# A change to a kernel

A Trainium2 kernel in raw Bass. Each change is traced through the code before it is run; then its result is given, and at the end why.

## The inputs

The reference program's inputs, by name, type and shape:

~~~text
x: float32 [6250, 256]
src: int32 [100000]
dst: int32 [100000]
edge_attr_3: float32 [100000, 3]
L0_gnn_W: float32 [256, 256]
L0_gnn_a_src: float32 [8, 32]
L0_gnn_a_dst: float32 [8, 32]
L0_gnn_edge_W: float32 [256, 3]
L0_gnn_edge_b: float32 [256]
L0_gnn_bias: float32 [256]
L0_mix_w_norm1: float32 [256]
L0_mix_w_qkv: float32 [256, 768]
L0_mix_w_out: float32 [256, 256]
L0_mix_b_out: float32 [256]
L0_mix_w_norm2: float32 [256]
L0_ffn_Wg: float32 [8, 256]
L0_ffn_bg: float32 [8]
L0_ffn_W1: float32 [8, 1024, 256]
L0_ffn_b1: float32 [8, 1024]
L0_ffn_W2: float32 [8, 256, 1024]
L0_ffn_b2: float32 [8, 256]
~~~

## The kernel

This version passes the check below. Parts that the changes do not touch are left out, as marked.

~~~python
from contextlib import ExitStack
import numpy as np
import concourse.bass as bass
from concourse import mybir
ALU = mybir.AluOpType
ACT = mybir.ActivationFunctionType
AX = mybir.AxisListType
F32 = mybir.dt.float32
BF16 = mybir.dt.bfloat16
I32 = mybir.dt.int32
P = 128
D = 256
KC = D // P
HEADS = 8
HD = D // HEADS
N = 6250
NT = 50
NP = NT * P
LAST = N // P
LAST_ROWS = N - LAST * P
HC = D + 2 * HEADS
HW = HD + 1
HX = HEADS * HW
QC = 3 * D
COL_V, COL_QK, WALL = HC, HC + D, HC + D + 2 * D
E = 100000
ET = 784
NS = 440
SG = 4
# ... lines 30 to 37 stand in the diff
RMS_EPS = 1e-6
ATT_EPS = 1e-6
# ... lines 40 to 55 left out
    def sem(name):
        made.append(ctx.enter_context(nc.semaphore(name)))
        return made[-1]
    clear_after(nc, ctx, made)
    return sem
def gather_semaphores(c, n):
    return [c.gathered.pop() for _ in range(n)]
# ... lines 63 to 80 left out
def fold_weights(nc, c, W, WT, a_src, a_dst, w_norm1, w_qkv, wall, x, x_all, stats):
    with ExitStack() as ctx:
        sb = lambda name, shape, dt=F32: ctx.enter_context(nc.sbuf_tensor(name, shape, dt))
        sem = semaphores(nc, ctx)
        w_rows = sb("w_rows", [P, KC, D])
        att = sb("att", [P, KC, 2 * HEADS])
        norm1 = sb("norm1", [P, KC])
        CH = 5
        CT = NT // CH
        x_in = [sem(f"x_in{n}") for n in range(CH)]
        weights_in, att_zero, att_in, folded, scaled = (
            sem("weights_in"), sem("att_zero"), sem("att_in"), sem("folded"), sem("scaled"))
# ... lines 93 to 140 left out
def wait_apart(eng, sem, value, passed):
    eng.wait_ge(sem, value)
    if not isinstance(value, int):
        eng.sem_inc(passed, 1)
def again(t, k):
    return not isinstance(t, int) or t >= k
def pipeline(eng, n, stages, unroll=2, straight=0):
    stages = [(*stage, n)[:3] for stage in stages]
    far, near = (pick(lag for lag, _, _ in stages) for pick in (max, min))
    def turn(T, r, j):
        for lag, fn, tiles in stages:
            t = T - lag if isinstance(T, int) else T + (r - lag)
            if not isinstance(T, int) or 0 <= t < tiles:
                fn(t, (r - lag) % unroll, j + (r - lag) // unroll)
    first = -(-max(far + 4, straight) // unroll) * unroll
    end = min(tiles + min(lag, 0) for lag, _, tiles in stages) // unroll * unroll
    for T in range(min(near, 0), first):
        turn(T, T % unroll, T // unroll)
    with eng.Fori(first // unroll, end // unroll) as j:
        for r in range(unroll):
            turn(j * unroll, r, j)
    for T in range(end, max(lag + tiles for lag, _, tiles in stages)):
        turn(T, T % unroll, T // unroll)
# ... lines 164 to 171 left out
    done(V.scalar_tensor_tensor(out=var[:], in0=var[:], scalar=1.0 / D, in1=half[:], op0=ALU.mult, op1=ALU.add))
def row_norms(nc, c, stats, mean, rstd, ms):
    with ExitStack() as ctx:
        sb = lambda name, shape, dt=F32: ctx.enter_context(nc.sbuf_tensor(name, shape, dt))
        sem = semaphores(nc, ctx)
# ... lines 177 to 180 left out
        def _(dve):
# ... lines 182 to 190 left out
            V.tensor_scalar(ms[:], ms[:], RMS_EPS, None, ALU.add)
        @block.gpsimd
        def _(pool):
# ... lines 194 to 200 stand in the diff
        R = 4
        xn, xT = sb("xn", [P, R, D]), sb("xT", [P, R, D])
        hrow, rest = sb("hrow", [P, R, HC]), sb("rest", [P, 2, HX])
# ... lines 204 to 208 left out
        h_out = [sem(f"h_out{s}") for s in range(R)]
# ... lines 210 to 215 left out
        def _(sp):
            def store_xn(t, s, i):
                sp.wait_ge(xn_ready, t + 1)
                sp.dma_start(xntab[bass.ds(t * P, P), :], xn[:, s, :]).then_inc(xn_out[s], 16)
            def store_xT(t, s, i):
                sp.wait_ge(xT_ready, t + 1)
                sp.dma_start(xTtab[bass.ds(t * P, P), :], xT[:, s, :]).then_inc(xT_out[s], 16)
# ... lines 223 to 231 stand in the diff
                sp.wait_ge(xn_out[s], 16 * uses)
                sp.wait_ge(xT_out[s], 16 * uses)
                sp.wait_ge(h_out[s], 32 * uses)
        @block.vector
        def _(dve):
            def normalise(t, s, i):
# ... lines 238 to 240 left out
                nc.vector.tensor_scalar(xn[:, s, :], at(x_all, t).rearrange("p o n -> p (o n)"),
                                        at(mean, t), at(rstd, t), ALU.subtract, ALU.mult).then_inc(xn_ready, 1)
# ... lines 243 to 269 left out
        def _(act):
# ... lines 271 to 276 left out
            def copy_h(t, s, i):
# ... lines 278 to 281 left out
                nc.scalar.copy(hrow[:, s, :], h_ps[s % 2]).then_inc(hrow_ready, 1)
            pipeline(act, NT, [(1, copy_xT), (2, copy_h)], R)
        @block.gpsimd
        def _(pool):
            def rest_of_first(t, s, i):
# ... lines 287 to 289 left out
                nc.gpsimd.tensor_tensor(rest[:, s % 2, :], hrow[:, s, 0:HX], part(t, 0), ALU.subtract
                                        ).then_inc(rest_ready, 1)
            def third_part(t, s, i):
# ... lines 293 to 309 stand in the diff
        v = sb("v", [P, R, KC, P + 1])
# ... lines 311 to 322 left out
        def _(sp):
            def load(t, s, i):
                if again(t, R):
                    sp.wait_ge(proj_made, t - R + 1)
                sp.dma_start(xT[:, s, :], xTtab[bass.ds(t * P, P), :]).then_inc(xT_in[s], 16)
            def store(t, s, i):
                sp.wait_ge(qk_ready, t + 1)
                sp.dma_start(qtab[bass.ds(t * P, P), :], qk[:, s, 0:D]).then_inc(q_out[s], 16)
            pipeline(sp, NT, [(0, load), (3, store)], R)
            for s in range(R):
                sp.wait_ge(q_out[s], 16 * len(range(s, NT, R)))
# ... lines 334 to 342 stand in the diff
            dve.wait_ge(r1_ready, 1)
            def negative_part(t, s, i):
# ... lines 345 to 347 left out
                nc.vector.tensor_copy(scale[:, s % 2:s % 2 + 1], r1[:, bass.ds(t, 1)]).then_inc(scale_ready, 1)
# ... lines 349 to 402 left out
        sb = lambda name, shape, dt=F32: ctx.enter_context(nc.sbuf_tensor(name, shape, dt))
        sem = semaphores(nc, ctx)
# ... lines 405 to 448 left out
def plan_steps(nc, c, dst_t, src_t, attr_t, edge_w, wparts, dl, src, keys, blocks, block_row,
               attr_parts, dlrows):
    with ExitStack() as ctx:
        sb = lambda name, shape, dt=F32: ctx.enter_context(nc.sbuf_tensor(name, shape, dt))
        sem = semaphores(nc, ctx)
# ... lines 454 to 620 left out
        def _(pe):
# ... lines 622 to 625 left out
            for g in range(SG):
                if g >= 2:
                    pe.wait_ge(taken, g - 1)
                for j, field in enumerate((dst_f, src_f, own)):
                    for e in range(2):
                        last = nc.tensor.transpose(c.ps[1 + 3 * (g % 2) + j][:, e * P:(e + 1) * P],
                                                   field[:, 2 * g + e, :], c.ident[:])
                last.then_inc(turned, 1)
def load_blocks(nc, eng, block_row, q):
# ... lines 635 to 666 stand in the diff
                for j in range(3):
                    sp.dma_start(att[12 * j:12 * j + 12, s, :],
                                 attr_parts[:, bass.ds(q * QUAD, QUAD), :].rearrange("c p e -> c (p e)")
# ... lines 670 to 696 stand in the diff
                for k in range(QUAD):
                    u, b = q * QUAD + k, k % 2
                    if again(u, 2):
                        pe.wait_ge(enc_ready, u - 1)
                    for e in range(2):
                        last = nc.tensor.matmul(enc_ps[b][:, e, :], att[:, s, (2 * k + e) * P:(2 * k + e + 1) * P],
                                                wparts[:], start=True, stop=True)
                    last.then_inc(enc_made, 1)
                    if again(u, 2):
                        pe.wait_ge(prod_ready, u - 1)
                    for e in range(2):
                        for j in range(3):
                            last = nc.tensor.matmul(hdst_ps[b][:, e, :], onehotT[:, s, 2 * k + e, :],
# ... lines 710 to 716 stand in the diff
                for k in range(QUAD):
                    u, b = q * QUAD + k, k % 2
                    act.wait_ge(enc_made, u + 1)
# ... lines 720 to 729 stand in the diff
                    dve.wait_ge(hdst_made, QUAD * (q - 1))
                V.tensor_scalar(onehotT[:, s % 2, :, :].rearrange("p k e -> p (k e)"), dl_all[:, s % 2, :], c.lane[:],
                                None, ALU.is_equal).then_inc(onehotT_ready, 1)
            def score(q, s, i):
                for k in range(QUAD + 1):
                    if k < QUAD:
                        u, b = q * QUAD + k, k % 2
                        dve.wait_ge(enc_ready, u + 1)
# ... lines 738 to 740 left out
                        V.tensor_tensor(prod[:, b], hdst_ps[b], enc[:, b], ALU.mult).then_inc(prod_ready, 1)
                    if k > 0:
                        u, b = q * QUAD + k - 1, (k - 1) % 2
                        dve.wait_ge(prod_ready, u + 1)
                        V.tensor_reduce(red[:, s % 2, 2 * k - 2:2 * k, :],
                                        prod[:, b].rearrange("p e (h d) -> p e h d", h=HEADS), AX.X, ALU.add
# ... lines 747 to 761 stand in the diff
FAR = 1e30
assert RC * RANGES == 2 * NS
def softmax_numerators(nc, c, keys, alpha, a, key, cross, xs):
    with ExitStack() as ctx:
        sb = lambda name, shape, dt=F32: ctx.enter_context(nc.sbuf_tensor(name, shape, dt))
        sem = semaphores(nc, ctx)
# ... lines 768 to 841 left out
        def _(dve):
# ... lines 843 to 863 left out
            for d in range(2):
# ... lines 865 to 880 left out
                dve.sem_inc(wants_dma, 1)
                dve.wait_ge(dma, 32 + 64 + 64 * d)
                done(V.tensor_tensor_scan(out, cuts, vals, carry[:, d:d + 1], ALU.add, ALU.max))
# ... lines 884 to 1072 stand in the diff
                if again(q, R):
# ... lines 1074 to 1092 stand in the diff
TOPK = 2
MT = (TOPK * N + EXPERTS * (P - 1)) // P
BW = HIDDEN + D
def finish_nodes(nc, c, acc, ytab, x1tab, gate_w, gate_b, biases, scores, bias_parts, w2t, w2, w2_in):
    with ExitStack() as ctx:
        sb = lambda name, shape, dt=F32: ctx.enter_context(nc.sbuf_tensor(name, shape, dt))
        sem = semaphores(nc, ctx)
        R = 4
        gw, gb = sb("gw", [P, KC, EXPERTS]), sb("gb", [P, EXPERTS])
        bias, bias_rest = sb("bias", [EXPERTS, BW]), sb("bias_rest", [EXPERTS, BW])
        bias16 = sb("bias16", [EXPERTS, 3, BW], BF16)
        y = sb("y7", [P, R, D])
        den, rec = sb("den7", [P, NN, HEADS]), sb("rec7", [P, NN, HEADS])
        stats = sb("stats7", [P, NN, 6])
        half, mean, var, rstd = (sb(n, [P, NN]) for n in ("half7", "mean7", "var7", "rstd7"))
# ... lines 1108 to 1118 left out
        heads = lambda ap: ap.rearrange("p (h d) -> p h d", h=HEADS)
# ... lines 1120 to 1218 left out
        sb = lambda name, shape, dt=F32: ctx.enter_context(nc.sbuf_tensor(name, shape, dt))
        sem = semaphores(nc, ctx)
# ... lines 1221 to 1226 left out
        both = sb("both", [P, NN, EXPERTS])
        both16, before = sb("both16", [P, NN * EXPERTS], BF16), sb("before", [P, P], BF16)
# ... lines 1229 to 1233 left out
        tile_id, passed = sb("tile_id", [P, MT]), sb("passed", [P, MT, EXPERTS])
# ... lines 1235 to 1327 left out
        sb = lambda name, shape, dt=F32: ctx.enter_context(nc.sbuf_tensor(name, shape, dt))
        sem = semaphores(nc, ctx)
        bias = sb("bias_rows", [3, EXPERTS, BW], BF16)
        ones16 = sb("ones3", [3, P], BF16)
        R = 4
# ... lines 1333 to 1336 left out
        x_in = [sem(f"x9_in{s}") for s in range(R)]
        y_out = [sem(f"y9_out{s}") for s in range(R)]
        xT_made, xT_ready, h_made, h_ready = sem("x9T_made"), sem("x9T_ready"), sem("h9_made"), sem("h9_ready")
        hT_made, hT_ready, y_made, y_ready = sem("h9T_made"), sem("h9T_ready"), sem("y9_made"), sem("y9_ready")
# ... lines 1341 to 1440 left out
        sb = lambda name, shape, dt=F32: ctx.enter_context(nc.sbuf_tensor(name, shape, dt))
        sem = semaphores(nc, ctx)
        R = 3
# ... lines 1444 to 1449 left out
        rows = lambda t: P if t < LAST else LAST_ROWS
# ... lines 1451 to 1488 left out
def build(nc, io):
    with ExitStack() as ctx:
        sb = lambda name, shape, dt=F32: ctx.enter_context(nc.sbuf_tensor(name, shape, dt))
        dram = lambda name, shape, dt=F32: nc.dram_tensor(name, shape, dt, kind="Internal").ap()
        c = Shared()
        c.banks = ctx.enter_context(nc.psum_tensor("banks", [P, 8, 512], F32))
        c.ps = [c.banks[:, b, :] for b in range(8)]
        c.ident = sb("ident", [P, P])
# ... lines 1497 to 1506 stand in the diff
        build_constants(nc, c)
        block_row = sb("block_row", [1, SG * P], I32)
# ... lines 1509 to 1511 left out
        hparts = big[:].rearrange("p (t j n) -> p t j n", t=NT, j=3)
        big32 = big[:].bitcast(F32)
        acc = big32[:, 0:NT * HX].rearrange("p (t n) -> p t n", t=NT)
        w1 = big32[:, 0:EXPERTS * KC * HIDDEN].rearrange("p (e c n) -> p e c n", e=EXPERTS, c=KC)
        blocks = dram("blocks", [1, SG * P], I32)
        attr_parts = dram("attr_parts", [12, SG * P, 2 * P], BF16)
        dlrows = dram("dlrows", [SG * P // QUAD, TILES * P], BF16)
        xs, ys = dram("xs", [MT * P, D]), dram("ys", [MT * P, D])
        with ExitStack() as edge_ctx:
            sb = lambda name, shape, dt=F32: edge_ctx.enter_context(nc.sbuf_tensor(name, shape, dt))
            dl, src, keys = sb("dl", [P, NS, 2]), sb("src", [P, NS, 2], I32), sb("keys", [P, NS, 2])
            wparts = sb("wparts", [36, HX], BF16)
            plan_steps(nc, c, io["dst"], io["src"], io["attr"], io["edge_w"], wparts, dl, src, keys, blocks,
                       block_row, attr_parts, dlrows)
            wall, ms = sb("wall", [P, KC, WALL]), sb("ms", [P, NT])
            with ExitStack() as node_ctx:
                nb = lambda name, shape: node_ctx.enter_context(nc.sbuf_tensor(name, shape, F32))
                x_all = nb("x_all", [P, NT, D])
                stats = nb("stats", [P, NT, 6])
                mean, rstd = nb("mean", [P, NT]), nb("rstd", [P, NT])
# ... lines 1532 to 1547 stand in the diff
            with nc.sbuf_tensor("scores", [P, NN, EXPERTS], F32) as scores:
                finish_nodes(nc, c, acc, ytab, x1tab, io["gate_w"], io["gate_b"], io["biases"], scores, bias_parts,
# ... lines 1550 to 1588 left out
    io = {n[3:]: nc.dram_tensor(n, a.shape, mybir.dt.from_np(a.dtype), kind="ExternalInput").ap()
          for n, a in arrays.items()}
# ... lines 1591 to 1594 left out
~~~

## The check

Each version is built for the chip and then run in the instruction-level simulator with its race detector on. The run must end, and the outputs must be finite and agree with the reference within bounds. A version can fail by a data race, a semaphore race, a deadlock, NaN or inf, wrong values, a read of memory that it has not written, or a refusal by the build. The simulator fills memory that was never written with NaN and refuses most reads of bytes that still belong to an earlier tile.

## Change 1, to the kernel above

~~~diff
--- before.py
+++ after.py
@@ -30,8 +30,9 @@
 QUAD = 4
 TILES = 2 * QUAD
 NQ = NS // QUAD
-EARLY = 20
-assert NS % QUAD == 0 and NQ % 2 == 0 and EARLY % 2 == 0
+EARLY = 12
+RING = 4
+assert NS % QUAD == 0 and NQ % 2 == 0 and EARLY % RING == 0
 assert (ET - 2) * P >= E
 assert 2 * NS >= (-(-E // P) + (NT - 2) + (NT - 1)) and NS <= SG * P
 LN_EPS = 1e-5
@@ -194,7 +195,7 @@
             pool.wait_ge(var_ready, 1)
             nc.gpsimd.tensor_tensor(rstd[:], half[:], c.minus_half[:].broadcast_to([P, NT]), ALU.pow
                                     ).then_inc(rstd_ready, 1)
-def project_graph(nc, c, x_all, mean, rstd, wall, hparts, htab, stab, xTtab, xntab):
+def project_graph(nc, c, x_all, mean, rstd, wall, hparts, htab, xTtab, xntab):
     with ExitStack() as ctx:
         sb = lambda name, shape, dt=F32: ctx.enter_context(nc.sbuf_tensor(name, shape, dt))
         sem = semaphores(nc, ctx)
@@ -223,9 +224,9 @@
             def store_h(t, s, i):
                 rows = bass.ds(t * P, P)
                 sp.wait_ge(hrow_ready, t + 1)
-                sp.dma_start(htab[rows, :].rearrange("p (h d) -> p h d", h=HEADS),
+                sp.dma_start(htab[rows, 0:D].rearrange("p (h d) -> p h d", h=HEADS),
                              hrow[:, s, 0:HX].rearrange("p (h d) -> p h d", h=HEADS)[:, :, 0:HD]).then_inc(h_out[s], 16)
-                sp.dma_start(stab[rows, :], hrow[:, s, HX:HC]).then_inc(h_out[s], 16)
+                sp.dma_start(htab[rows, D:HX], hrow[:, s, HX:HC]).then_inc(h_out[s], 16)
             pipeline(sp, NT, [(0, store_xn), (1, store_xT), (2, store_h)], R)
             for s in range(R):
                 uses = len(range(s, NT, R))
@@ -293,17 +294,17 @@
                 pool.wait_ge(part2_ready, t + 1)
                 nc.gpsimd.tensor_tensor(part(t, 2), rest[:, s % 2, :], part(t, 1), ALU.subtract).then_inc(parts_made, 1)
             pipeline(pool, NT, [(1, third_part), (0, rest_of_first)], R)
-def gather_s_src(nc, q, stab, src, s_src, gathered):
+def gather_rows(nc, q, htab, src, msg, gathered):
     for k in range(TILES):
-        col = (q * TILES + k) * HEADS
         nc.gpsimd.indirect_dma_start(
-            s_src[:, col:col + HEADS], None, stab,
+            msg[:, q % RING, k, :], None, htab,
             bass.IndirectOffsetOnAxis(ap=src[:, q * QUAD + k // 2, k % 2:k % 2 + 1], axis=0)).then_inc(gathered, 16)
-def project_dense(nc, c, ms, r1, wall, xTtab, qtab, stab, src, s_src):
+def project_dense(nc, c, ms, r1, wall, xTtab, qtab, htab, mtab, src, s_src, msg):
     with ExitStack() as ctx:
         sb = lambda name, shape, dt=F32: ctx.enter_context(nc.sbuf_tensor(name, shape, dt))
         sem = semaphores(nc, ctx)
-        gathered, = gather_semaphores(c, 1)
+        rows_in, rows_out = gather_semaphores(c, RING), gather_semaphores(c, RING)
+        collected = sem("early_collected")
         R = 4
         xT, qk = sb("xT2", [P, R, D]), sb("qk", [P, R, 2 * D])
         neg, pos = sb("neg", [P, 2, 2 * D]), sb("pos", [P, 2, 2 * D])
@@ -334,9 +335,21 @@
         @block.gpsimd
         def _(pool):
             nc.gpsimd.tensor_tensor(r1[:], ms[:], c.minus_half[:].broadcast_to([P, NT]), ALU.pow).then_inc(r1_ready, 1)
-            for q in range(EARLY):
-                gather_s_src(nc, q, stab, src, s_src, gathered)
-            pool.wait_ge(gathered, 16 * TILES * EARLY)
+            for q in range(EARLY + 1):
+                if q < EARLY:
+                    if q >= RING:
+                        pool.wait_ge(rows_out[q % RING], 16 * (q // RING))
+                        pool.wait_ge(collected, q - RING + 1)
+                    gather_rows(nc, q, htab, src, msg, rows_in[q % RING])
+                if q >= 1:
+                    o, s = q - 1, (q - 1) % RING
+                    pool.wait_ge(rows_in[s], 16 * TILES * (o // RING + 1))
+                    nc.gpsimd.dma_start(mtab[o, :, :].rearrange("p (k d) -> p k d", k=TILES), msg[:, s, :, 0:D]
+                                        ).then_inc(rows_out[s], 16)
+                    nc.gpsimd.tensor_copy(s_src[:, o * TILES * HEADS:(o + 1) * TILES * HEADS].rearrange(
+                        "p (k h) -> p k h", k=TILES), msg[:, s, :, D:HX]).then_inc(collected, 1)
+            for s in range(RING):
+                pool.wait_ge(rows_out[s], 16 * (EARLY // RING))
         @block.vector
         def _(dve):
             nc.vector.memset(v[:, :, :, P:P + 1], 1.0).then_inc(one_ready, 1)
@@ -635,32 +648,55 @@
     _, blocks = nc.values_load_multi_w_load_instructions(block_row[0:1, bass.ds(q * QUAD, QUAD)], engines=[eng],
                                                          min_val=0, max_val=NT - 1)
     return blocks
-def score_edges(nc, c, wparts, hparts, stab, attr_parts, dlrows, src, block_row, alpha):
+def mix_tile(fn):
+    def run(q, s, i):
+        if s % 2 == 0:
+            fn(2 * i + s // 2, s // 2, i)
+    return run
+def score_edges_and_mix(nc, c, wparts, hparts, htab, mtab, attr_parts, dlrows, src, block_row, alpha, msg, mix, ksum,
+                        b_out, qtab, xntab, ytab, ss):
     with ExitStack() as ctx:
         sb = lambda name, shape, dt=F32: ctx.enter_context(nc.sbuf_tensor(name, shape, dt))
         sem = semaphores(nc, ctx)
         att = sb("att_cols", [36, 2, QUAD * 2 * P], BF16)
         dl_all = sb("dl_all", [P, 2, TILES * P], BF16)
         onehotT = sb("onehotT", [P, 2, TILES, P], BF16)
-        R = 4
-        GT = 2 * TILES
-        stage, ssrc = sb("src_stage", [P, R, GT], I32), sb("ssrc", [P, R, GT, HEADS])
+        R = RING
         enc, prod = sb("enc", [P, 2, 2, HX]), sb("eprod", [P, 2, 2, HX])
         red = sb("red", [P, 2, TILES, HEADS])
         att_in = [sem(f"attr_in{s}") for s in range(2)]
         dl_in = [sem(f"dl_in{s}") for s in range(2)]
-        ssrc_in = gather_semaphores(c, R)
-        staged, onehotT_ready = sem("staged"), sem("onehotT_ready")
+        rows_in = gather_semaphores(c, R)
+        rows_out = [sem(f"rows_out{s}") for s in range(R)]
+        onehotT_ready = sem("onehotT_ready")
         enc_made, enc_ready, hdst_made, prod_ready = (
             sem("enc_made"), sem("enc_ready"), sem("hdst_made"), sem("eprod_ready"))
-        collected = sem("s_src_collected")
         red_ready, sum_step, alpha_ready = sem("red_ready"), sem("sum_step"), sem("alpha_ready")
+        b_full = sb("b_full", [P, D])
+        q2, xn2 = sb("q2", [P, 2, D]), sb("xn2", [P, 2, D])
+        qprod, qz, qT = sb("qprod", [P, D]), sb("qz", [P, 2, D]), sb("qT", [P, 2, D])
+        den, z = sb("den", [P, HEADS]), sb("z", [P, HEADS])
+        h, squared = sb("h2", [P, 2, D]), sb("h2_squared", [P, D])
+        b_zero, b_in = sem("b_zero"), sem("b_in")
+        qx_in = [sem(f"qx_in{s}") for s in range(2)]
+        h_out = [sem(f"h2_out{s}") for s in range(2)]
+        q_step = sem("mix_q_step")
+        qz_ready, qT_made, qT_ready, att_made = sem("qz_ready"), sem("qT_made"), sem("qT_ready"), sem("att_made")
+        h_ready, ss_ready = sem("h_ready"), sem("ss_ready")
         block = ctx.enter_context(nc.Block())
         enc_ps = [c.banks[:, b:b + 2, 0:HX] for b in (0, 2)]
         hdst_ps = [c.banks[:, b:b + 2, 0:HX] for b in (4, 6)]
+        qT_ps = [c.banks[:, b:b + 2, HX:HX + P] for b in (0, 2)]
+        att_ps = [c.banks[:, b:b + 2, HX:HX + P] for b in (4, 6)]
+        heads = lambda ap: ap.rearrange("p (h d) -> p h d", h=HEADS)
+        halves = lambda ap: ap.rearrange("p (c n) -> p c n", c=KC)
+        NM = 2 * NN
         @block.sync
         def _(sp):
+            sp.wait_ge(b_zero, 1)
+            sp.dma_start(b_full[0:1, :], b_out.rearrange("(o d) -> o d", o=1)).then_inc(b_in, 16)
             def load(q, s, i):
+                s, i = s % 2, 2 * i + s // 2
                 if again(q, 2):
                     sp.wait_ge(enc_made, QUAD * (q - 1))
                     sp.wait_ge(onehotT_ready, q - 1)
@@ -670,27 +706,39 @@
                                  ).then_inc(att_in[s], 16)
                 sp.dma_start(dl_all[:, s, :], dlrows[bass.ds(q, 1), :].broadcast_to([P, TILES * P])
                              ).then_inc(dl_in[s], 16)
-            pipeline(sp, NQ, [(0, load)])
+            def store_rows(q, s, i):
+                if isinstance(q, int) and q < EARLY:
+                    return
+                sp.wait_ge(rows_in[s], 16 * TILES * (i - EARLY // R + 1))
+                sp.dma_start(mtab[bass.ds(q, 1), :, :].rearrange("o p (k d) -> p (o k) d", k=TILES), msg[:, s, :, 0:D]
+                             ).then_inc(rows_out[s], 16)
+            def load_qx(t, s, i):
+                if again(t, 2):
+                    sp.wait_ge(h_ready, t - 1)
+                for buf, table in ((q2, qtab), (xn2, xntab)):
+                    sp.dma_start(buf[:, s, :], table[bass.ds(t * P, P), :]).then_inc(qx_in[s], 16)
+            def store_h(t, s, i):
+                sp.wait_ge(h_ready, t + 1)
+                sp.dma_start(ytab[bass.ds(t * P, P), :], h[:, s, :]).then_inc(h_out[s], 16)
+            pipeline(sp, NQ, [(0, load), (0, mix_tile(load_qx), NM), (4, mix_tile(store_h), NM), (2, store_rows)], R,
+                     straight=EARLY + R)
+            for s in range(R):
+                sp.wait_ge(rows_out[s], 16 * (len(range(s, NQ, R)) - EARLY // R))
+            for s in range(2):
+                sp.wait_ge(h_out[s], 16 * len(range(s, NN, 2)))
         @block.gpsimd
         def _(pool):
-            def gather(g, s, i):
-                if again(g, R):
-                    pool.wait_ge(collected, g - R + 1)
-                nc.gpsimd.tensor_copy(stage[:, s, :], src[:, bass.ds(2 * g * QUAD + EARLY * QUAD, 2 * QUAD), :].rearrange(
-                    "p n e -> p (n e)")).then_inc(staged, 1)
-                wait_apart(pool, staged, g + 1, c.passed)
-                for k in range(GT):
-                    nc.gpsimd.indirect_dma_start(
-                        ssrc[:, s, k, :], None, stab,
-                        bass.IndirectOffsetOnAxis(ap=stage[:, s, k:k + 1], axis=0)).then_inc(ssrc_in[s], 16)
-            def collect(g, s, i):
-                pool.wait_ge(ssrc_in[s], 16 * GT * (i + 1))
-                nc.gpsimd.tensor_copy(alpha[:, bass.ds(g * GT * HEADS + EARLY * TILES * HEADS, GT * HEADS)],
-                                      ssrc[:, s, :, :].rearrange("p k h -> p (k h)")).then_inc(collected, 1)
-            pipeline(pool, (NQ - EARLY) // 2, [(2, collect), (0, gather)], R)
+            for q in range(EARLY, NQ):
+                n = (q - EARLY) // R
+                if n:
+                    pool.wait_ge(rows_out[q % R], 16 * n)
+                    pool.wait_ge(sum_step, q - R + 1)
+                gather_rows(nc, q, htab, src, msg, rows_in[q % R])
         @block.tensor
         def _(pe):
+            pe.wait_ge(b_in, 16)
             def expand(q, s, i):
+                s, i = s % 2, 2 * i + s // 2
                 blk = load_blocks(nc, mybir.EngineType.PE, block_row, q)
                 pe.wait_ge(att_in[s], 48 * (i + 1))
                 pe.wait_ge(onehotT_ready, q + 1)
@@ -710,7 +758,25 @@
                                                     hparts[:, bass.ds(blk[k], 1), j, :].rearrange("p o n -> p (o n)"),
                                                     start=(j == 0), stop=(j == 2))
                     last.then_inc(hdst_made, 1)
-            pipeline(pe, NQ, [(0, expand)])
+            def transpose_q(t, s, i):
+                pe.wait_ge(qz_ready, t + 1)
+                if again(t, 2):
+                    pe.wait_ge(qT_ready, t - 1)
+                for k in range(KC):
+                    last = nc.tensor.transpose(qT_ps[s][:, k, :], qz[:, s, k * P:(k + 1) * P], c.ident[:])
+                last.then_inc(qT_made, 1)
+            def attend(t, s, i):
+                pe.wait_ge(qT_ready, t + 1)
+                if again(t, 2):
+                    pe.wait_ge(h_ready, t - 1)
+                for m in range(KC):
+                    for k in range(KC):
+                        nc.tensor.matmul(att_ps[s][:, m, :], qT[:, s, k * P:(k + 1) * P], mix[:, k, m * P:(m + 1) * P],
+                                         start=(k == 0), stop=False)
+                    last = nc.tensor.matmul(att_ps[s][:, m, :], c.ones[:], b_full[:, m * P:(m + 1) * P],
+                                            start=False, stop=True)
+                last.then_inc(att_made, 1)
+            pipeline(pe, NQ, [(1, mix_tile(transpose_q), NM), (2, mix_tile(attend), NM), (0, expand)], R)
         @block.scalar
         def _(act):
             def relu(q, s, i):
@@ -720,10 +786,22 @@
                     if again(u, 2):
                         act.wait_ge(prod_ready, u - 1)
                     nc.scalar.activation(enc[:, b], enc_ps[b], ACT.Relu).then_inc(enc_ready, 1)
-            pipeline(act, NQ, [(0, relu)])
+            def copy_qT(t, s, i):
+                act.wait_ge(qT_made, t + 1)
+                if again(t, 2):
+                    act.wait_ge(att_made, t - 1)
+                nc.scalar.copy(halves(qT[:, s, :]), qT_ps[s]).then_inc(qT_ready, 1)
+            def squares(t, s, i):
+                act.wait_ge(h_ready, t + 1)
+                if again(t, 1):
+                    act.wait_ge(ss_ready, t)
+                nc.scalar.activation(squared[:], h[:, s, :], ACT.Square,
+                                     accum_out=ss[:, bass.ds(t, 1)]).then_inc(ss_ready, 1)
+            pipeline(act, NQ, [(1, mix_tile(copy_qT), NM), (3, mix_tile(squares), NM), (0, relu)], R)
         @block.vector
         def _(dve):
             V = nc.vector
+            V.memset(b_full[:], 0.0).then_inc(b_zero, 1)
             def onehots(q, s, i):
                 dve.wait_ge(dl_in[s % 2], 16 * (2 * i + s // 2 + 1))
                 if again(q, 2):
@@ -747,15 +825,39 @@
                                         ).then_inc(red_ready, 1)
             def close(q, s, i):
                 dve.wait_ge(red_ready, QUAD * (q + 1))
-                r = red[:, s % 2, :, :].rearrange("p k h -> p (k h)")
-                if not isinstance(q, int) or q >= EARLY:
-                    dve.wait_ge(collected, 2 * i + s // 2 - EARLY // 2 + 1)
-                s_src = alpha[:, bass.ds(q * TILES * HEADS, TILES * HEADS)]
+                r = red[:, s % 2, :, :]
+                mine = alpha[:, bass.ds(q * TILES * HEADS, TILES * HEADS)].rearrange("p (k h) -> p k h", k=TILES)
+                if isinstance(q, int) and q < EARLY:
+                    s_src = mine
+                else:
+                    dve.wait_ge(rows_in[s], 16 * TILES * (i - EARLY // R + 1))
+                    s_src = msg[:, s, :, D:HX]
                 V.tensor_tensor(r, r, s_src, ALU.add).then_inc(sum_step, 1)
                 dve.wait_ge(sum_step, q + 1)
-                V.scalar_tensor_tensor(out=alpha[:, bass.ds(q * TILES * HEADS, TILES * HEADS)], in0=r, scalar=0.2,
-                                       in1=r, op0=ALU.mult, op1=ALU.max).then_inc(alpha_ready, 1)
-            pipeline(dve, NQ, [(0, onehots), (2, close), (1, score)], R, straight=EARLY + R)
+                V.scalar_tensor_tensor(out=mine, in0=r, scalar=0.2, in1=r, op0=ALU.mult, op1=ALU.max
+                                       ).then_inc(alpha_ready, 1)
+            def normalise_q(t, s, i):
+                dve.wait_ge(qx_in[s], 32 * (i + 1))
+                V.tensor_tensor(qprod[:], q2[:, s, :], ksum[:], ALU.mult).then_inc(q_step, 1)
+                dve.wait_ge(q_step, 4 * t + 1)
+                V.tensor_reduce(den[:], heads(qprod[:]), AX.X, ALU.add).then_inc(q_step, 1)
+                dve.wait_ge(q_step, 4 * t + 2)
+                V.tensor_scalar(den[:], den[:], ATT_EPS, None, ALU.add).then_inc(q_step, 1)
+                dve.wait_ge(q_step, 4 * t + 3)
+                V.reciprocal(z[:], den[:]).then_inc(q_step, 1)
+                dve.wait_ge(q_step, 4 * t + 4)
+                if again(t, 2):
+                    dve.wait_ge(qT_made, t - 1)
+                V.tensor_tensor(heads(qz[:, s, :]), heads(q2[:, s, :]),
+                                z[:].unsqueeze(2).broadcast_to([P, HEADS, HD]), ALU.mult).then_inc(qz_ready, 1)
+            def add_residual(t, s, i):
+                dve.wait_ge(att_made, t + 1)
+                if again(t, 2):
+                    dve.wait_ge(ss_ready, t - 1)
+                    dve.wait_ge(h_out[s], 16 * i)
+                V.tensor_tensor(halves(h[:, s, :]), att_ps[s], halves(xn2[:, s, :]), ALU.add).then_inc(h_ready, 1)
+            pipeline(dve, NQ, [(0, onehots), (0, mix_tile(normalise_q), NM), (3, mix_tile(add_residual), NM),
+                               (2, close), (1, score)], R, straight=EARLY + R)
 RANGES = P // HEADS
 RC = 2 * NS // RANGES
 RL = RC * P
@@ -884,189 +986,112 @@
             V.scalar_tensor_tensor(out=a, in0=key, scalar=-0.5 * FAR, in1=a, op0=ALU.max, op1=ALU.subtract
                                    ).then_inc(ready, 1)
 NN = NT - 1
-def sum_messages_and_mix(nc, c, htab, dl, src, block_row, alpha, acc, mix, ksum, x, bias, b_out, w_norm2, qtab,
-                         xntab, ytab):
+def sum_messages(nc, c, mtab, dl, block_row, alpha, acc, x, bias, w_norm2, ss, ytab):
     with ExitStack() as ctx:
         sb = lambda name, shape, dt=F32: ctx.enter_context(nc.sbuf_tensor(name, shape, dt))
         sem = semaphores(nc, ctx)
-        R = 4
+        R = RING
         onehot = sb("onehot32", [P, 2, TILES, P])
-        stage, msg = sb("src_stage2", [P, R, TILES], I32), sb("msg", [P, R, TILES, HX])
-        rows_in = gather_semaphores(c, R)
-        staged, onehot_ready, msg_ready, sums_made = (
-            sem("staged2"), sem("onehot32_ready"), sem("msg_ready"), sem("sums_made"))
+        msg = sb("msg2", [P, R, TILES, HX])
+        rows_in = [sem(f"rows_in{s}") for s in range(R)]
+        onehot_ready, msg_ready, sums_made = sem("onehot32_ready"), sem("msg_ready"), sem("sums_made")
         acc_ready, weights_ready = sem("acc_ready"), sem("weights_ready")
         rows_sb = sb("rows_in", [P, 2, D])
-        b_row = sb("b_row", [1, D])
-        q2, xn2, x2 = sb("q2", [P, 2, D]), sb("xn2", [P, 2, D]), sb("x2", [P, 2, D])
-        prod, qz, qT = sb("prod", [P, 2, D]), sb("qz", [P, 2, D]), sb("qT", [P, 2, D])
-        den, z = sb("den", [P, 2, HEADS]), sb("z", [P, 2, HEADS])
-        h, scaled = sb("h2", [P, 2, D]), sb("h2_scaled", [P, 2, D])
-        ss, r2 = sb("ss", [P, 2]), sb("r2", [P, 2])
-        y = sb("y", [P, 2, D])
+        x2, h, y = sb("x2", [P, 2, D]), sb("h3", [P, 2, D]), sb("y", [P, 2, D])
+        r2 = sb("r2", [P, NN])
         setup_in = sem("setup_in")
-        qx_in = [sem(f"qx_in{s}") for s in range(2)]
-        x_in = [sem(f"x2_in{s}") for s in range(2)]
+        hx_in = [sem(f"hx_in{s}") for s in range(2)]
         y_out = [sem(f"y_out{s}") for s in range(2)]
-        q_step, y_step = sem("mix_q_step"), sem("mix_y_step")
-        qz_ready, qT_made, qT_ready, att_made = sem("qz_ready"), sem("qT_made"), sem("qT_ready"), sem("att_made")
-        h_ready, ss_ready, mean_ready, r2_ready, y_ready = (
-            sem("h_ready"), sem("ss_ready"), sem("mean_ready"), sem("r2_ready"), sem("y_ready"))
+        y_step, y_ready = sem("mix_y_step"), sem("y_ready")
         block = ctx.enter_context(nc.Block())
         SB = 4
         sum_ps = [c.ps[b][:, 0:HX] for b in range(SB)]
-        qT_ps = [c.ps[b][:, 0:D] for b in (4, 5)]
-        att_ps = [c.ps[b][:, 0:D] for b in (6, 7)]
-        heads = lambda ap: ap.rearrange("p (h d) -> p h d", h=HEADS)
         NM = 2 * NN
-        def tile_of(fn):
-            def run(q, s, i):
-                if s % 2 == 0:
-                    fn(2 * i + s // 2, s // 2, i)
-            return run
         @block.sync
         def _(sp):
             for j, row in enumerate((bias, w_norm2)):
                 sp.dma_start(rows_sb[:, j, :], row.rearrange("(o d) -> o d", o=1).broadcast_to([P, D])
                              ).then_inc(setup_in, 16)
-            sp.dma_start(b_row[:], b_out.rearrange("(o d) -> o d", o=1)).then_inc(setup_in, 16)
-            def load_qx(t, s, i):
-                if again(t, 2):
-                    sp.wait_ge(h_ready, t - 1)
-                for buf, table in ((q2, qtab), (xn2, xntab)):
-                    sp.dma_start(buf[:, s, :], table[bass.ds(t * P, P), :]).then_inc(qx_in[s], 16)
-            def load_x(t, s, i):
+            def load_rows(q, s, i):
+                if again(q, R):
+                    sp.wait_ge(sums_made, QUAD * (q - R + 1))
+                sp.dma_start(msg[:, s, :, 0:D], mtab[bass.ds(q, 1), :, :].rearrange("o p (k d) -> p (o k) d", k=TILES)
+                             ).then_inc(rows_in[s], 16)
+            def load_hx(t, s, i):
                 if again(t, 2):
                     sp.wait_ge(y_ready, t - 1)
-                sp.dma_start(x2[:, s, :], x[bass.ds(t * P, P), :]).then_inc(x_in[s], 16)
+                for buf, table in ((h, ytab), (x2, x)):
+                    sp.dma_start(buf[:, s, :], table[bass.ds(t * P, P), :]).then_inc(hx_in[s], 16)
             def store(t, s, i):
                 sp.wait_ge(y_ready, t + 1)
                 sp.dma_start(ytab[bass.ds(t * P, P), :], y[:, s, :]).then_inc(y_out[s], 16)
-            pipeline(sp, NM, [(0, tile_of(load_qx)), (2, tile_of(load_x)), (6, tile_of(store))], R)
+            pipeline(sp, NQ, [(0, load_rows), (0, mix_tile(load_hx), NM), (3, mix_tile(store), NM)], R)
             for s in range(2):
                 sp.wait_ge(y_out[s], 16 * len(range(s, NN, 2)))
         @block.gpsimd
         def _(pool):
-            def gather(q, s, i):
-                if again(q, R):
-                    pool.wait_ge(rows_in[s], 16 * TILES * i)
-                    pool.wait_ge(sums_made, QUAD * (q - R + 1))
-                wait_apart(pool, staged, q + 1, c.passed)
-                for k in range(TILES):
-                    nc.gpsimd.indirect_dma_start(
-                        msg[:, s, k, 0:D], None, htab,
-                        bass.IndirectOffsetOnAxis(ap=stage[:, s, k:k + 1], axis=0)).then_inc(rows_in[s], 16)
-            def inverse(t, s, i):
-                if again(t, 2):
-                    pool.wait_ge(y_ready, t - 1)
-                wait_apart(pool, ss_ready, t + 1, c.passed)
-                nc.gpsimd.tensor_scalar(r2[:, s:s + 1], ss[:, s:s + 1], 1.0 / D, RMS_EPS, ALU.mult,
-                                        ALU.add).then_inc(mean_ready, 1)
-                pool.wait_ge(mean_ready, t + 1)
-                nc.gpsimd.tensor_tensor(r2[:, s:s + 1], r2[:, s:s + 1], c.minus_half[:],
-                                        ALU.pow).then_inc(r2_ready, 1)
-            pipeline(pool, NQ, [(6, tile_of(inverse), NM), (0, gather)], R)
+            G = nc.gpsimd
+            G.tensor_scalar(r2[:], ss[:], 1.0 / D, RMS_EPS, ALU.mult, ALU.add).then_inc(y_step, 1)
+            pool.wait_ge(y_step, 1)
+            G.tensor_tensor(r2[:], r2[:], c.minus_half[:].broadcast_to([P, NN]), ALU.pow).then_inc(y_step, 1)
+            pool.wait_ge(y_step, 2)
+            pool.wait_ge(setup_in, 32)
+            def finish(t, s, i):
+                pool.wait_ge(hx_in[s], 32 * (i + 1))
+                if again(t, 2):
+                    pool.wait_ge(y_out[s], 16 * i)
+                G.tensor_scalar(y[:, s, :], h[:, s, :], r2[:, bass.ds(t, 1)], None, ALU.mult).then_inc(y_step, 1)
+                G.tensor_tensor(x2[:, s, :], x2[:, s, :], rows_sb[:, 0, :], ALU.add).then_inc(y_step, 1)
+                pool.wait_ge(y_step, 5 * t + 4)
+                G.tensor_tensor(y[:, s, :], y[:, s, :], rows_sb[:, 1, :], ALU.mult).then_inc(y_step, 1)
+                G.tensor_tensor(h[:, s, :], h[:, s, :], x2[:, s, :], ALU.add).then_inc(y_step, 1)
+                pool.wait_ge(y_step, 5 * t + 6)
+                G.tensor_tensor(y[:, s, :], y[:, s, :], h[:, s, :], ALU.add).then_inc(y_step, 1)
+                pool.wait_ge(y_step, 5 * t + 7)
+                pool.sem_inc(y_ready, 1)
+            pipeline(pool, NN, [(0, finish)])
         @block.vector
         def _(dve):
             V = nc.vector
             V.memset(acc, 0.0).then_inc(acc_ready, 1)
-            dve.wait_ge(setup_in, 48)
-            def stage_sources(q, s, i):
-                if again(q, R):
-                    dve.wait_ge(rows_in[s], 16 * TILES * i)
-                V.tensor_copy(stage[:, s, :], src[:, bass.ds(q * QUAD, QUAD), :].rearrange("p n e -> p (n e)")
-                              ).then_inc(staged, 1)
-            def onehots(q, s, k):
-                for e in range(2):
-                    V.tensor_scalar(onehot[:, s % 2, 2 * k + e, :], c.lane16[:],
-                                    dl[:, bass.ds(q * QUAD + k, 1), e:e + 1].rearrange("p a b -> p (a b)"),
-                                    None, ALU.is_equal).then_inc(onehot_ready, 1)
-            def steps(q, s, i):
-                inside = not isinstance(q, int)
-                if again(q, 1):
-                    blk = load_blocks(nc, mybir.EngineType.DVE, block_row, q - 1)
-                if inside or q < NQ:
-                    dve.wait_ge(rows_in[s], 16 * TILES * (i + 1))
+            def onehots(q, s, i):
+                if again(q, 2):
+                    dve.wait_ge(sums_made, QUAD * (q - 1))
+                V.tensor_tensor(onehot[:, s % 2, :, :], c.lane16[:].unsqueeze(1).broadcast_to([P, TILES, P]),
+                                dl[:, bass.ds(q * QUAD, QUAD), :].rearrange("p n e -> p (n e)").unsqueeze(2).broadcast_to(
+                                    [P, TILES, P]), ALU.is_equal).then_inc(onehot_ready, 1)
+            def weigh(q, s, i):
+                dve.wait_ge(rows_in[s], 16 * (i + 1))
+                for k in range(2):
+                    m = msg[:, s, 4 * k:4 * k + 4, 0:D].rearrange("p e (h d) -> p e h d", h=HEADS)
+                    w = alpha[:, bass.ds((2 * q + k) * 4 * HEADS, 4 * HEADS)].rearrange("p (e h) -> p e h", e=4)
+                    V.tensor_tensor(m, m, w.unsqueeze(3).broadcast_to([P, 4, HEADS, HD]), ALU.mult
+                                    ).then_inc(msg_ready, 1)
+            def accumulate(q, s, i):
+                blk = load_blocks(nc, mybir.EngineType.DVE, block_row, q)
                 for k in range(QUAD):
-                    if inside or q < NQ:
-                        m = msg[:, s, 2 * k:2 * k + 2, 0:D].rearrange("p e (h d) -> p e h d", h=HEADS)
-                        w = alpha[:, bass.ds((q * QUAD + k) * 2 * HEADS, 2 * HEADS)].rearrange("p (e h) -> p e h", e=2)
-                        V.tensor_tensor(m, m, w.unsqueeze(3).broadcast_to([P, 2, HEADS, HD]), ALU.mult
-                                        ).then_inc(msg_ready, 1)
-                    if again(q, 1):
-                        u = (q - 1) * QUAD + k
-                        rows = acc[:, bass.ds(blk[k], 1), :].rearrange("p o n -> p (o n)")
-                        dve.wait_ge(sums_made, u + 1)
-                        dve.wait_ge(acc_ready, u + 1)
-                        V.tensor_tensor(rows, sum_ps[k % SB], rows, ALU.add).then_inc(acc_ready, 1)
-                    if inside or q + 1 < NQ:
-                        onehots(q + 1, s + 1, k)
-            def normalise_q(t, s, i):
-                dve.wait_ge(qx_in[s], 32 * (i + 1))
-                V.tensor_tensor(prod[:, s, :], q2[:, s, :], ksum[:], ALU.mult).then_inc(q_step, 1)
-                dve.wait_ge(q_step, 4 * t + 1)
-                V.tensor_reduce(den[:, s, :], heads(prod[:, s, :]), AX.X, ALU.add).then_inc(q_step, 1)
-                dve.wait_ge(q_step, 4 * t + 2)
-                V.tensor_scalar(den[:, s, :], den[:, s, :], ATT_EPS, None, ALU.add).then_inc(q_step, 1)
-                dve.wait_ge(q_step, 4 * t + 3)
-                V.reciprocal(z[:, s, :], den[:, s, :]).then_inc(q_step, 1)
-                dve.wait_ge(q_step, 4 * t + 4)
-                if again(t, 2):
-                    dve.wait_ge(qT_made, t - 1)
-                V.tensor_tensor(heads(qz[:, s, :]), heads(q2[:, s, :]),
-                                z[:, s, :].unsqueeze(2).broadcast_to([P, HEADS, HD]), ALU.mult).then_inc(qz_ready, 1)
-            def add_residual(t, s, i):
-                dve.wait_ge(att_made, t + 1)
-                if again(t, 2):
-                    dve.wait_ge(ss_ready, t - 1)
-                V.tensor_tensor(h[:, s, :], att_ps[s], xn2[:, s, :], ALU.add).then_inc(h_ready, 1)
-            def finish(t, s, i):
-                if again(t, 2):
-                    dve.wait_ge(y_out[s], 16 * i)
-                dve.wait_ge(x_in[s], 16 * (i + 1))
-                V.tensor_tensor(y[:, s, :], x2[:, s, :], rows_sb[:, 0, :], ALU.add)
-                dve.wait_ge(r2_ready, t + 1)
-                V.scalar_tensor_tensor(out=scaled[:, s, :], in0=h[:, s, :], scalar=r2[:, s:s + 1],
-                                       in1=rows_sb[:, 1, :], op0=ALU.mult, op1=ALU.mult).then_inc(y_step, 1)
-                dve.wait_ge(y_step, 2 * t + 1)
-                V.tensor_tensor(y[:, s, :], y[:, s, :], h[:, s, :], ALU.add).then_inc(y_step, 1)
-                dve.wait_ge(y_step, 2 * t + 2)
-                V.tensor_tensor(y[:, s, :], y[:, s, :], scaled[:, s, :], ALU.add).then_inc(y_ready, 1)
-            for k in range(QUAD):
-                onehots(0, 0, k)
-            pipeline(dve, NQ, [(1 - R, stage_sources), (0, tile_of(normalise_q), NM), (3, tile_of(add_residual), NM), (0, steps, NQ + 1),
-                               (6, tile_of(finish), NM)], R)
+                    u = q * QUAD + k
+                    rows = acc[:, bass.ds(blk[k], 1), :].rearrange("p o n -> p (o n)")
+                    dve.wait_ge(sums_made, u + 1)
+                    dve.wait_ge(acc_ready, u + 1)
+                    V.tensor_tensor(rows, sum_ps[k % SB], rows, ALU.add).then_inc(acc_ready, 1)
+            pipeline(dve, NQ, [(0, onehots), (0, weigh), (1, accumulate)], R)
         @block.tensor
         def _(pe):
-            pe.wait_ge(setup_in, 48)
             def reduce(q, s, i):
-                pe.wait_ge(onehot_ready, TILES * (q + 1))
+                pe.wait_ge(onehot_ready, q + 1)
                 pe.wait_ge(weights_ready, q + 1)
                 for k in range(QUAD):
                     u = q * QUAD + k
-                    pe.wait_ge(msg_ready, u + 1)
+                    if k % 2 == 0:
+                        pe.wait_ge(msg_ready, 2 * q + k // 2 + 1)
                     if again(u, SB):
                         pe.wait_ge(acc_ready, u - SB + 2)
                     for e in range(2):
                         last = nc.tensor.matmul(sum_ps[k % SB], onehot[:, s % 2, 2 * k + e, :],
                                                 msg[:, s, 2 * k + e, :], start=(e == 0), stop=(e == 1))
                     last.then_inc(sums_made, 1)
-            def transpose_q(t, s, i):
-                pe.wait_ge(qz_ready, t + 1)
-                if again(t, 2):
-                    pe.wait_ge(qT_ready, t - 1)
-                for k in range(KC):
-                    last = nc.tensor.transpose(qT_ps[s][:, k * P:(k + 1) * P], qz[:, s, k * P:(k + 1) * P],
-                                               c.ident[:])
-                last.then_inc(qT_made, 1)
-            def attend(t, s, i):
-                pe.wait_ge(qT_ready, t + 1)
-                if again(t, 2):
-                    pe.wait_ge(h_ready, t - 1)
-                for k in range(KC):
-                    nc.tensor.matmul(att_ps[s], qT[:, s, k * P:(k + 1) * P], mix[:, k, :], start=(k == 0), stop=False)
-                nc.tensor.matmul(att_ps[s], c.ones[0:1, :], b_row[:], start=False, stop=True).then_inc(att_made, 1)
-            pipeline(pe, NQ, [(1, tile_of(transpose_q), NM), (2, tile_of(attend), NM), (0, reduce)], R)
+            pipeline(pe, NQ, [(0, reduce)], R)
         @block.scalar
         def _(act):
             def copy_weights(q, s, i):
@@ -1074,19 +1099,7 @@
                     act.wait_ge(sums_made, QUAD * (q - R + 1))
                 nc.scalar.copy(msg[:, s, :, D:HX], alpha[:, bass.ds(q * TILES * HEADS, TILES * HEADS)].rearrange(
                     "p (k h) -> p k h", k=TILES)).then_inc(weights_ready, 1)
-            def copy_qT(t, s, i):
-                act.wait_ge(qT_made, t + 1)
-                if again(t, 2):
-                    act.wait_ge(att_made, t - 1)
-                nc.scalar.copy(qT[:, s, :], qT_ps[s]).then_inc(qT_ready, 1)
-            def squares(t, s, i):
-                act.wait_ge(h_ready, t + 1)
-                if again(t, 2):
-                    act.wait_ge(r2_ready, t - 1)
-                    act.wait_ge(y_ready, t - 1)
-                nc.scalar.activation(scaled[:, s, :], h[:, s, :], ACT.Square,
-                                     accum_out=ss[:, s:s + 1]).then_inc(ss_ready, 1)
-            pipeline(act, NQ, [(0, copy_weights), (1, tile_of(copy_qT), NM), (3, tile_of(squares), NM)], R)
+            pipeline(act, NQ, [(0, copy_weights)], R)
 EXPERTS = 8
 HIDDEN = 1024
 HIC = HIDDEN // P
@@ -1497,10 +1510,10 @@
         c.ones = sb("ones", [P, P])
         c.zeros, c.lane = sb("zeros", [P, D]), sb("lane", [P, 1])
         c.minus_half = sb("minus_half", [P, 1])
-        c.gathered = [ctx.enter_context(nc.semaphore(f"gathered{s}")) for s in range(16)]
+        c.gathered = [ctx.enter_context(nc.semaphore(f"gathered{s}")) for s in range(20)]
         c.passed = ctx.enter_context(nc.semaphore("passed"))
         c.lane16 = sb("lane16", [P, P], BF16)
-        htab, stab = dram("htab", [NP, D]), dram("stab", [NP, HEADS])
+        htab, mtab = dram("htab", [NP, HX]), dram("mtab", [NQ, P, TILES * D])
         qtab, xntab = dram("qtab", [NP, D]), dram("xntab", [NP, D])
         xTtab = dram("xTtab", [NP, D])
         ytab = dram("ytab", [NP, D])
@@ -1532,16 +1545,20 @@
                 fold_weights(nc, c, io["W"], io["WT"], io["a_src"], io["a_dst"], io["w_norm1"], io["w_qkv"], wall,
                              io["x"], x_all, stats)
                 row_norms(nc, c, stats, mean, rstd, ms)
-                project_graph(nc, c, x_all, mean, rstd, wall, hparts, htab, stab, xTtab, xntab)
+                project_graph(nc, c, x_all, mean, rstd, wall, hparts, htab, xTtab, xntab)
             alpha = sb("alpha", [P, 2 * NS * HEADS])
-            with nc.sbuf_tensor("r1", [P, NT], F32) as r1:
-                project_dense(nc, c, ms, r1, wall, xTtab, qtab, stab, src, alpha)
-            mix, ksum = sb("mix", [P, KC, D]), sb("ksum", [P, D])
-            mix_weights(nc, c, io["w_out"], mix, ksum)
-            score_edges(nc, c, wparts, hparts, stab, attr_parts, dlrows, src, block_row, alpha)
+            ss = sb("ss", [P, NN])
+            with ExitStack() as gather_ctx:
+                gb = lambda name, shape: gather_ctx.enter_context(nc.sbuf_tensor(name, shape, F32))
+                msg = gb("msg", [P, RING, TILES, HX])
+                with nc.sbuf_tensor("r1", [P, NT], F32) as r1:
+                    project_dense(nc, c, ms, r1, wall, xTtab, qtab, htab, mtab, src, alpha, msg)
+                mix, ksum = gb("mix", [P, KC, D]), gb("ksum", [P, D])
+                mix_weights(nc, c, io["w_out"], mix, ksum)
+                score_edges_and_mix(nc, c, wparts, hparts, htab, mtab, attr_parts, dlrows, src, block_row, alpha, msg,
+                                    mix, ksum, io["b_out"], qtab, xntab, ytab, ss)
             softmax_numerators(nc, c, keys, alpha, big32[:, 0:RL], big32[:, RL:2 * RL], dram("cross", [4, 2, P]), xs)
-            sum_messages_and_mix(nc, c, htab, dl, src, block_row, alpha, acc, mix, ksum, io["x"], io["gnn_bias"],
-                                 io["b_out"], io["w_norm2"], qtab, xntab, ytab)
+            sum_messages(nc, c, mtab, dl, block_row, alpha, acc, io["x"], io["gnn_bias"], io["w_norm2"], ss, ytab)
         x1tab = dram("x1tab", [NP, D])
         bias_parts = dram("bias_parts", [3, EXPERTS, BW], BF16)
         with nc.sbuf_tensor("w2", [P, EXPERTS, HIC, D], F32) as w2, nc.semaphore("w2_in") as w2_in:
~~~

### Trace

1. The hunks, in the diff's order.
- Constants: EARLY 20 to 12; new RING = 4.
- `project_graph`: `stab` folds into `htab[rows, D:HX]`, with `htab` now [NP, 264].
- `gather_rows`: gathers 264-wide rows into `msg[:, q % RING, k, :]`.
- `project_dense`: eight gather semaphores, `collected`, an early gather/store loop, final `rows_out` waits.
- `score_edges_and_mix`: attention mix joins scoring. New `qT_ps` and `att_ps` are columns 264:392 of banks 0-3 and 4-7. Adds `rows_out`, `store_rows`, `load_qx`, `store_h`, transposes, `attend`, `squares` and a zeroed `b_full`.
- `close`: reads s_src from `msg`.
- `sum_messages`: reloads rows from `mtab`; Pool does the final node step; one-hots become one tensor_tensor per q.
- `build`: 20 gather semaphores, `mtab`, `ss`, scoped `msg`, `mix` and `ksum`.

2. Tables. `hrow[:, s, HX:HC]` is 272 - 264 = 8 columns, and `htab[rows, D:HX]` is 264 - 256 = 8. Both stores still add 16 to `h_out`, matching `32 * uses`. Every column of a gathered row is therefore written.

3. Early loop. At q=1, o=0 waits `rows_in[0]` for 128, stores, and copies to `s_src`. At q=4 Pool waits `rows_out[0]` >= 16 and `collected` >= 1, both raised by work issued at q=1. At q=11 it needs `rows_out[3]` >= 32 (o=3, 7) and `collected` >= 8 (o=0..7, issued by q=8). At q=12 only o=11 remains, waiting `rows_in[3]` >= 384. The final waits ask 48 = three stores per slot. Slot reuse is ordered against both readers, so no hang or overwrite follows.

4. Later gathers. For q=16, n=1: `rows_out[0]` >= 16 (the store of q=12) and `sum_step` >= 13 (close 0..12). SP and DVE each wait `rows_in[s]` >= 128*(i-2); q=12 has i=3, giving 128. The last, q=109, has s=1, i=27, n=24. `straight=EARLY + R` makes the first 16 turns straight-line, so with lag 2 the dynamic trips begin at q=14 and the `isinstance(q, int) and q < EARLY` tests are resolved by then. Twelve gather semaphores are popped here out of 20; the count rose by 4 while the printed pops rose from 9 to 12, so it covers them.

5. Space in scoring, bytes per partition:
- hparts 79200; constants and `block_row` about 4400; dl, src and keys 10560; wparts 528; wall 8320; ms 200; alpha 28160; ss 196.
- msg 33792; mix and ksum 3072.
- Scoring buffers: 12288 + 8448 + 512 + 13376 = 34624.

The sum is about 203050 against the 208 KiB (212992) that the Trainium skill's SBUF page gives as usable. Unprinted allocations remain, but the printed total fits.

6. Can the combined pipelines deadlock? Take t=5 (q=10). DVE turn 10 makes qz; PE turn 11 transposes; ACT turn 11 copies before relu(11); PE turn 12 attends after expand(11); DVE turn 13 adds after score(11) at turn 12; ACT turn 13 squares; SP turn 14 stores. expand(11) needs prods only through u=45, which DVE turn 12 makes. DVE's `h_out[s]` wait at turn 13 needs the store of t=3, at SP turn 10. Each wait points to an earlier turn. With NM=98 the loop ends at 96 and the tail finishes t=48. No cycle appears.

7. PSUM sharing: does anything keep ACT and PE apart in one bank? Take t=2, s=0: `qT_ps[0]` is banks 0-1, columns 264:392, and `enc_ps[0]` is banks 0-1, columns 0:264.
- PE turn 5 runs `transpose_q(2)`, which ends with `last.then_inc(qT_made, 1)`, then expand(5).
- ACT turn 5 runs `act.wait_ge(qT_made, t + 1)` and then `nc.scalar.copy(halves(qT[:, s, :]), qT_ps[s])`, reading banks 0-1.
- For u=20, b=0, PE waits `enc_ready` >= 19, meaning relus through u=18. Those precede `copy_qT(2)` in ACT's queue. PE then writes `enc_ps[0]`, again banks 0-1.

`qT_ready` is awaited by PE only in `attend(2)` at turn 6, or in `transpose_q(4)` at turn 9. The `att_in` and `onehotT_ready` waits concern SP and DVE work. So the copy and the u=20 matmuls both become eligible right after the transposes, and nothing orders them. The bytes are disjoint but the bank and all four quadrants are the same.

8. The same gap runs the other way. At turn 5 the transpose into banks 0-1 waits for `qz_ready` >= 3 and `qT_ready` >= 1. The last expand(4) waits, at u=19, were `enc_ready` >= 18 and `prod_ready` >= 18, covering u <= 17. relu u=18 reads banks 0-1 and may still be running. `qz_ready` >= 3 comes from DVE turn 4, which follows score only through q=2 (u <= 11), so it does not close this either.

9. Banks 4-7. `attend(2)` at PE turn 6 follows expand(5), whose final `prod_ready` >= 22 covers u <= 21. DVE's prod for u=22 reads `hdst_ps[0]`, banks 4-5, and `attend(2)` writes `att_ps[0]` in those banks. Its waits, `qT_ready` and `h_ready` >= 1, do not include that prod.

10. Would disjoint columns excuse this? The Trainium skill's PSUM page says no: engines in the same bank and quadrant collide even at different addresses, and the hardware raises an error rather than arbitrating. Semaphores must guard bank and quadrant. Within PE alone the sharing is sound: accumulation groups are issued one after another, so a start flag does not cut an open group.

11. `attend` operands: `c.ones[:]` with `b_full`, zeroed by `b_zero` and row 0 loaded under `b_in`, adds the bias once. `add_residual` and the product each have one PSUM input. No fault here.

12. `sum_messages`. `y_step` starts at 2 and gains five per tile: waits 5t+4, 5t+6, 5t+7 match. `onehots(q)` waits `sums_made` 4(q-1), releasing q-2's slot. `load_rows` waits 4(q-3). `msg_ready` gains two per q, matching 2q + k//2 + 1. `load_hx` of a ytab tile precedes its overwrite through `y_ready`. These close.

13. Ranking. The earliest and firmest finding is step 7: at the first transposed tiles, ACT's copy and PE's next scoring matmul use the same banks unordered, with steps 8 and 9 alike. The remaining doubt is whether the check's race detector counts disjoint columns of one bank. The forecast is a PSUM bank conflict.

Verdict before the run: it fails with a data race (chance of passing: 36 in 100).

### Result

The version failed with a data race.

~~~text
PsumBankConflict: PSUM bank conflict (core 0): PE WRITE(banks) and the earlier Activation READ(banks) both use PSUM bank 0, partitions 0-31, and nothing orders them: the earlier instruction is Activation instruction #253 and engine PE is only synchronized with Activation instructions through #252.
Prior Instruction I-9817 : ACT Activation wait:S[eprod_ready]>=1 out=[dt.float32@enc_set:[[1056, 128], [1, 528]]] in=[dt.float32@banks_set:[[4096, 128], [512, 2], [1, 264]], 0, 1, 0] func=ActivationFunctionType.Relu  update:S[enc_ready]++1
Current Instruction I-5872 :  PE Matmult wait:S[qz_ready]>=1 out=[dt.float32@banks_set+264:[[4096, 128], [1, 128]]] in=[dt.float32@ident_set:[[128, 128], [1, 128]], dt.float32@qz_set:[[512, 128], [1, 128]]] start_tensor_calc=True stop_tensor_calc=True is_transpose=True tile_size=(128, 128) tile_position=(0, 0) 
~~~

## Trying a fix

Step 8 found this fault, at its first tile: the PE write waiting `qz_ready` >= 1 is `transpose_q(0)`, and Activation #253, waiting `eprod_ready` >= 1, is the relu of u=2 on banks 0-1. Steps 7 and 9, and `add_residual`'s read, leave three sibling gaps, so PE needs waits on both sides.

~~~diff
--- before.py
+++ after.py
@@ -761,4 +761,5 @@
             def transpose_q(t, s, i):
                 pe.wait_ge(qz_ready, t + 1)
+                pe.wait_ge(enc_ready, QUAD * (2 * t + 1))
                 if again(t, 2):
                     pe.wait_ge(qT_ready, t - 1)
@@ -766,6 +767,8 @@
                     last = nc.tensor.transpose(qT_ps[s][:, k, :], qz[:, s, k * P:(k + 1) * P], c.ident[:])
                 last.then_inc(qT_made, 1)
+                pe.wait_ge(qT_ready, t + 1)
             def attend(t, s, i):
                 pe.wait_ge(qT_ready, t + 1)
+                pe.wait_ge(prod_ready, QUAD * (2 * t + 2))
                 if again(t, 2):
                     pe.wait_ge(h_ready, t - 1)
@@ -777,4 +780,5 @@
                                             start=False, stop=True)
                 last.then_inc(att_made, 1)
+                pe.wait_ge(h_ready, t + 1)
             pipeline(pe, NQ, [(1, mix_tile(transpose_q), NM), (2, mix_tile(attend), NM), (0, expand)], R)
         @block.scalar
~~~

`transpose_q(t)` follows expand(2t) and `attend(t)` follows expand(2t+1), so 8t+4 relus and 8t+8 products cover every earlier reader; the trailing waits hold the next scoring matmuls behind `copy_qT` and `add_residual`. The risk is deadlock: DVE turn 2t+3 reaches `add_residual(t)` through `onehots(2t+3)`, which needs only counts from expand(2t+1), so no cycle shows. The later `sum_messages` has not run yet and could hide a second fault. Chance of passing: 75 in 100.

The patched version passed the check.

The pass confirms that the four added waits close the bank conflicts, step 9's included, without a deadlock; the patched version was not run on a chip. It cures the fault, and no wait was tested alone. It orders more than needed: for even t, 8t+3 relus would do, and the trailing waits hold matmuls for the other bank pair too, giving up that overlap. The forecast's "needs only counts from expand(2t+1)" is false: `onehots` also waits `dl_in`, raised by the SP's loads.

## Why change 1 failed

The rule is the one on the Trainium skill's PSUM page: bank and quadrant count, not bytes. Before the change the mix stood in `sum_messages_and_mix`, a later function than `score_edges`, and had `c.ps` banks 4 to 7 to itself there. Scoring's products read banks 4 to 7 too, but in the earlier function, so the block with the mix held no relu or product of scoring. A chip would be harmed if the two overlap: the page measured `PSUM_COLLISION`, status 1004 and wrong data.

The trace in hindsight. The forecast was right. Step 8 decided it; it worked the case at t=2 against relu u=18, and the reported pair is the same gap at t=0.

Step 13 is false: "The earliest and firmest finding is step 7". At t=0 PE issues the transpose before expand(1), so step 8's pair comes first, and it is the one reported.

Step 7's pair and step 9's hold by the code but were not reported. The patched version keeps the shared banks and orders both pairs, through `qT_ready` >= t+1 and `prod_ready` >= 8t+8.

The result settles the closing doubt: disjoint columns of one bank do count. Step 6 says "Each wait points to an earlier turn", which is false as worded: by its own account expand(11), at PE turn 11, waits for prods that DVE turn 12 makes, and ACT's copy waits for the transpose of its own turn 11. Its conclusion that there is no cycle stands: the patched version keeps these turns, with tighter waits, and its run ended.

Step 5 admitted unprinted allocations; the run got past the build.

To carry over. When a change puts a second stage's PSUM tile into unused columns of a bank, check that any two accesses to that bank and quadrant from different engines, reads and writes alike and whatever their columns, are ordered one way or the other. Start with the first tile, where the `again` guards skip waits.
